# A change to a kernel

A Trainium2 kernel in raw Bass. Each change is traced through the code before it is run; then its result is given, and at the end why.

## The inputs

From the reference program:

~~~python
kernel_name = 'mk_macaron_d1_jaxref_r8_9af496'
~~~

The reference program's inputs, by name, type and shape:

~~~text
L0_attn_x: float32 [16, 256, 128]
L0_attn_W_in: float32 [256, 128]
L0_attn_conv_w: float32 [128, 1, 5]
L0_attn_conv_b: float32 [128]
L0_attn_a_param: float32 [128]
L0_attn_W_out: float32 [128, 128]
L0_attn_ln_w: float32 [128]
L0_attn_ln_b: float32 [128]
L0_ffn_router_weight: float32 [32, 128]
L0_ffn_router_bias: float32 [32]
L0_ffn_gate_w: float32 [32, 64, 128]
L0_ffn_up_w: float32 [32, 64, 128]
L0_ffn_down_w: float32 [32, 128, 64]
L0_ffn_shared_gate_w: float32 [128, 128]
L0_ffn_shared_up_w: float32 [128, 128]
L0_ffn_shared_down_w: float32 [128, 128]
~~~

## The kernel

This version passes the check below. Parts that the changes do not touch are left out, as marked.

~~~python
from contextlib import ExitStack
import concourse.bass as bass
from concourse import mybir
F32 = mybir.dt.float32
F32R = mybir.dt.float32r
I32 = mybir.dt.int32
ALU = mybir.AluOpType
ACT = mybir.ActivationFunctionType
AX = mybir.AxisListType
P = 128
SEQS, SEQ = 16, 256
BLK = 512
NBLK = SEQS * SEQ // BLK
TT = BLK // P
SB = BLK // SEQ
E, I = 32, 64
NPAIR = E * I // P
NT = NPAIR + 1
NG, PG = 4, E // 4
GTOP, TOP = 2, 4
SCALE = 2.5
K = 5
PADK = K // 2
EPS = 1e-5
FAR, GONE = -2.0e38, -3.0e38
LAG = 3
AHEAD = 4
ORDER = [(1, b) for b in range(AHEAD)] + [f for b in range(NBLK - AHEAD) for f in ((4, b), (1, b + AHEAD))]
ORDER += [(4, b) for b in range(NBLK - AHEAD, NBLK)]
RING = 4
BANKS = 2
NBATCH = 14
EARLY = 2
WARM = 14
BATCHES = (0, NBATCH - 1) + tuple(range(1, NBATCH - 1))
BY_SCALAR = range(3, 6)
LOWS_BEHIND = (6, 7, 8, 9)
LATE = 10
LATE_TILES = (1, 3, 5, 7)
FIRST_LATE_TILE = 13
def lows_by_vector(n):
    return sum(i not in BY_SCALAR for i in range(n))
def pair_tile(q):
    return 4 + 12 * (q // 4) + q % 4
SHARED = 52
def gate_tile(j):
    return pair_tile(j - 1) if j else SHARED
def up_tile(j):
    return gate_tile(j) + (4 if j else 1)
def down_tile(j):
    return gate_tile(j) + (8 if j else 2)
CHUNKS = ((0, 2), (2, 4), (4, 8), (8, 12), (12, 16))
def chunk_of(q):
    return next(c for c, (lo, hi) in enumerate(CHUNKS) if lo <= q < hi)
WIN_G, WIN_V, WOUT, WROUTER = 0, 1, 2, 3
class Steps:
    def __init__(self, engine, sem, base):
        self.engine, self.sem, self.base, self.n = engine, sem, base, 0
    def done(self, instruction):
        instruction.then_inc(self.sem, 1)
        self.n += 1
    def wait(self):
        self.engine.wait_ge(self.sem, self.base + self.n)
def macaron_kernel(nc, x, W_in, conv_w, conv_b, a_param, W_out, ln_w, ln_b, router_w, router_b,
# ... lines 65 to 67 left out
    with ExitStack() as ctx:
        def sb(name, shape, dt=F32):
            return ctx.enter_context(nc.sbuf_tensor(name, shape, dt))
        def psum(name):
            return ctx.enter_context(nc.psum_tensor(name, [P, BLK], F32))
        def sem(name):
            return ctx.enter_context(nc.semaphore(name))
# ... lines 75 to 81 left out
        side_te = side_td[:, :, 0:E]
        raw = sb("raw", [P, NPAIR * 4, P])
        wb = raw[:, :, :].rearrange("p (q c) d -> p q (c d)", q=NPAIR)
        wT_hbm = nc.dram_tensor("wT_hbm", [E, BLK], F32, kind="Internal").ap()
        wt_hi = sb("wt_hi", [P, NBATCH * 4, P], F32R)
        wt_lo = sb("wt_lo", [P, NBATCH * 4, P], F32R)
        ident = sb("ident", [P, P])
        spread = [sb(f"spread{q}", [P, TT, P]) for q in range(EARLY)]
        neg_ident = sb("neg_ident", [P, P], F32R)
        zeros = sb("zeros", [P, P])
# ... lines 92 to 105 left out
        decay = sb("decay", [P, BLK])
        silu_sb = sb("silu_sb", [P, BLK])
        weighted = [sb("weighted0", [P, BLK]), sb("weighted1", [P, BLK])]
        hid = [sb(f"hid{n}", [P, BLK]) for n in range(RING)]
        hid_hi = [sb(f"hid_hi{n}", [P, BLK], F32R) for n in range(RING)]
        hid_lo = [sb(f"hid_lo{n}", [P, BLK], F32R) for n in range(RING)]
        LN = (1, 2, 3, 4)
# ... lines 113 to 122 left out
        def spare(k, b):
            return b % 2 == 1 and (k == 4 or k == 1 and b < AHEAD)
        def hi_of(k, b):
            return spare_xT[0][:, :] if spare(k, b) else xT_hi[k][:, :]
        def lo_of(k, b):
            return spare_xT[1][:, :] if spare(k, b) else xT_lo[k][:, :]
        x_ln = sb("x_ln", [P, TT, P])
        x_res = sb("x_res", [P, TT, P])
# ... lines 131 to 175 left out
        first_var = sem("first_var")
        first_normed = sem("first_normed")
        pool_const = sem("pool_const")
        dve_const = sem("dve_const")
        a_done = sem("a_done")
        w_transposed = sem("w_transposed")
        w_hi_done = sem("w_hi_done")
        w_lo_done = sem("w_lo_done")
        w_rest = sem("w_rest")
        w_lo_copied = sem("w_lo_copied")
        wT_stored = sem("wT_stored")
        early_spread = sem("early_spread")
        early_copied = sem("early_copied")
        wb_loaded = [sem(f"wb_loaded{c}") for c in range(len(CHUNKS))]
        gate_ready = sem("gate_ready")
        up_ready = sem("up_ready")
        silu_done = sem("silu_done")
        weighted_done = sem("weighted_done")
        hid_done = sem("hid_done")
        hid_hi_done = sem("hid_hi_done")
        hid_lo_done = sem("hid_lo_done")
        down_done = sem("down_done")
        ffn_copied = {k: sem(f"ffn_copied{k}") for k in (1, 4)}
        ffn_transposed = {k: sem(f"ffn_transposed{k}") for k in (1, 4)}
        ffn_added = {k: sem(f"ffn_added{k}") for k in (1, 4)}
        ln_stats = {k: sem(f"ln_stats{k}") for k in LN}
        ln_scale = {k: sem(f"ln_scale{k}") for k in LN}
        ln_normed = {k: sem(f"ln_normed{k}") for k in LN}
        xn_transposed = {k: sem(f"xn_transposed{k}") for k in (1, 2, 4)}
        xT_hi_done = {k: sem(f"xT_hi_done{k}") for k in (1, 2, 4)}
        xT_lo_done = {k: sem(f"xT_lo_done{k}") for k in (1, 2, 4)}
        logits_ready = {k: sem(f"logits_ready{k}") for k in (1, 4)}
        logit_silu_done = {k: sem(f"logit_silu_done{k}") for k in (1, 4)}
        route = {k: sem(f"route{k}") for k in (1, 4)}
        route_transposed = {k: sem(f"route_transposed{k}") for k in (1, 4)}
        wT_done = {k: sem(f"wT_done{k}") for k in (1, 4)}
        x_ln_loaded = sem("x_ln_loaded")
# ... lines 213 to 228 left out
        ROUTE = 26
        def at(table, b):
            return [(name, slot, b) for name, slot in table.items()]
        def even(first, last, n=ROUTE):
            return tuple(first + int(i * (last - first) * 2 / (n - 1) + 0.5) / 2 for i in range(n))
        ADD = {"copy ffn 1": 1, "transpose ffn 1": 4, "add ffn 1": 8.5}
        PROJECT = {"stats 2": 1.5, "meanvar 2": 2, "norm 2": 2, "normalise 2": 3, "transpose 2": 9, "xT high 2": 9,
# ... lines 236 to 239 left out
        PREPARE = {"transpose 1": 0, "xT high 1": 1, "xT low 1": 1, "router 1": 2, "silu logits 1": 3,
                   "route 1": even(2, 12), "weights 1": 13}
        MIXER = {"conv": (0, 0, 0, 0, 0.5, 1.5), "y high": 5, "y low": 5, "mixer out": 9, "mixer sum": 12.5,
# ... lines 243 to 245 left out
        OUTPUT = {"copy ffn 4": 2, "transpose ffn 4": 5, "halve ffn": 6, "add ffn 4": 7}
        NEXT = {"stats 1": 13.5, "meanvar 1": 15, "norm 1": 14, "normalise 1": 16}
        BEGIN = [
# ... lines 249 to 253 left out
            [
                ({"copy ffn 1": 2, "transpose ffn 1": 3, "add ffn 1": 5.5}, 0),
                ({"stats 2": 5.5, "meanvar 2": 5.5, "norm 2": 6, "normalise 2": 7, "transpose 2": 10, "xT high 2": 10,
                  "xT low 2": 10, "mixer gate": 11, "tanh gate": 11, "mixer value": 13, "copy value": 13,
                  "add ln_b": 16}, 0),
                ({"conv": (15, 15.5, 16.5, 16.5, None, None)}, 0),
                ({"transpose 1": 0, "xT high 1": 0, "xT low 1": 0, "router 1": 1, "silu logits 1": 3,
                  "route 1": even(2, 12), "weights 1": 14}, 2),
                ({"stats 1": 11, "meanvar 1": 14.5, "norm 1": 14, "normalise 1": 16}, 3),
            ],
            [
                ({"conv": (None, None, None, None, 0, 0), "y high": 0, "y low": 1, "mixer out": 6, "mixer sum": 6.5,
                  "stats 3": 6.5}, 0),
                ({"meanvar 3": 6.5, "norm 3": 7, "normalise 3": 8, "scale 3": 8, "x2": 9, "stats 4": 13,
# ... lines 268 to 275 left out
            [
                ({"transpose 4": 0, "xT high 4": 0, "xT low 4": 0.5, "router 4": 2, "silu logits 4": 4,
                  "route 4": even(2.5, 12.5), "weights 4": 15}, 0),
                ({"conv": (0, 0, 0, 0.5, 1.5, 2.5), "y high": 3, "y low": 3, "mixer out": 6, "mixer sum": 8,
                  "stats 3": 12}, 1),
                ({"copy ffn 1": 1, "transpose ffn 1": 4, "add ffn 1": 3.5}, 2),
# ... lines 282 to 284 left out
        END = [
            [
                ({"conv": (0.5, 1, 1.5, 2.5, 3.5, 4.5), "y high": 5, "y low": 4, "mixer out": 7, "mixer sum": 7.5,
                  "stats 3": 8.5}, 5),
                ({"meanvar 3": 10, "norm 3": 10, "normalise 3": 11, "scale 3": 11, "x2": 12, "stats 4": 14,
# ... lines 290 to 297 left out
            [
                ({"conv": (0, 0, 0.5, 0.5, 2.5, 3.5), "y high": 5, "y low": 5, "mixer out": 7, "mixer sum": 8,
                  "stats 3": 8.5}, 6),
                ({"meanvar 3": 10, "norm 3": 10, "normalise 3": 12, "scale 3": 12, "x2": 12, "stats 4": 14,
# ... lines 302 to 308 left out
                  "route 4": even(2.5, 12), "weights 4": 14}, 6),
                ({"copy ffn 4": 2, "transpose ffn 4": 5, "halve ffn": 5, "add ffn 4": 9}, 4),
                ({"stats 2": 0.5, "meanvar 2": 2, "norm 2": 0, "normalise 2": 2, "transpose 2": 9, "xT high 2": 9,
                  "xT low 2": 8.5, "mixer gate": 10, "tanh gate": 10, "mixer value": 11, "copy value": 12,
                  "add ln_b": 12}, 7),
                ({"conv": (13, 13.5, 14, 14.5, 15, 15.5), "y high": 16, "y low": 16}, 7),
            ],
            [
                ({"mixer out": 1, "mixer sum": 0.5, "stats 3": 1, "meanvar 3": 1, "norm 3": 1, "normalise 3": 2,
                  "scale 3": 2, "x2": 3, "stats 4": 4, "meanvar 4": 5, "norm 4": 5, "normalise 4": 7,
                  "transpose 4": 8, "xT high 4": 9, "xT low 4": 9, "router 4": 10, "silu logits 4": 11,
                  "route 4": even(10, 14), "weights 4": 15}, 7),
                ({"copy ffn 4": 1, "transpose ffn 4": 3, "halve ffn": 6, "add ffn 4": 6}, 5),
            ],
            [
                ({"copy ffn 4": 2, "transpose ffn 4": 7, "halve ffn": 7, "add ffn 4": 13}, 6),
            ],
        ]
        def steps_beside(k, b):
            u = ORDER.index((k, b))
            if u < len(BEGIN):
                return [step for table, block in BEGIN[u] for step in at(table, block)]
            if u >= len(ORDER) - len(END):
                return [step for table, block in END[u - len(ORDER)] for step in at(table, block)]
            if k == 1:
                return at(MIXER, b - 2) + at(ROUTE4, b - 3) + at(OUTPUT, b - 4) + at(NEXT, b + 1)
            return at(NORM4, b + 1) + at(PROJECT, b + 2) + at(ADD, b + 3) + at(PREPARE, b + 4)
        def due(steps, name, slot):
            return [b for step, when, b in steps if step == name and when == slot]
        def parts_due(steps, name, slot):
            return [(part, b) for step, when, b in steps if step == name
                    for part, part_slot in enumerate(when) if part_slot == slot]
        LOGITS_READ = 2
        MIX = K + 1
        block = ctx.enter_context(nc.Block())
        setup_banks = 2 * [gate_ps[0], gate_ps[1], mixed] + [gate_ps[1], up_ps[1], mixed, down_ps] + 4 * [mixed]
        rest_banks = {3: up_ps[0], 4: up_ps[1], 5: down_ps}
        early_bank = [side, routed]
        first_logits = up_ps[1][:, :].rearrange("p (t d) -> p t d", t=TT)[:, :, 0:E]
        def setup_bank(n):
            return setup_banks[n][:, :]
        def rest_bank(n):
            return rest_banks[n][:, :]
        def batch(t, i):
            return t[:, 4 * BATCHES[i]:4 * BATCHES[i] + 4, :].rearrange("p n c -> p (n c)")
        def first_tile(k, b):
            return ORDER.index((k, b)) * NT
        def first_pair(k, b):
            return ORDER.index((k, b)) * NPAIR
        FIRST_LOW_ON_VECTOR = len(ORDER) * NT - 2
        last_bank = [side, mixed]
        @block.sync
        def _(sp):
            def load_x_ln(b):
                if b > 0:
                    sp.wait_ge(ln_normed[1], b)
                sp.dma_start(x_ln[:, :, :], x_blk[b]).then_inc(x_ln_loaded, 16)
            def load_x_res(b):
                if b > 0:
                    sp.wait_ge(ffn_added[1], b)
                sp.dma_start(x_res[:, :, :], x_blk[b]).then_inc(x_res_loaded, 16)
            def broadcast_weights(k, b):
                u = ORDER.index((k, b))
                sp.wait_ge(wT_done[k], b + 1)
                if u > 0:
                    for c, loaded in enumerate(wb_loaded):
                        if c > 0 or u > 1:
                            sp.wait_ge(loaded, (u if c else u - 1) * 32)
                sp.dma_start(wT_hbm.rearrange("e (t p) -> (e t) p", t=TT), wT[k][:, :]).then_inc(wT_stored, 16)
                sp.wait_ge(wT_stored, u * 16 + 16)
                for c, (lo, hi) in enumerate(CHUNKS):
                    if u == 0 and hi == EARLY:
                        continue
                    if u == 0:
                        sp.wait_ge(w_transposed, min(hi + 1, NBATCH))
                        sp.wait_ge(w_rest, max(min(hi + 1, BY_SCALAR[-1] + 1) - BY_SCALAR[0], 1))
                    else:
                        sp.wait_ge(weighted_done, (u - 1) * NPAIR + hi)
                    for half in range(2):
                        rows = wT_hbm.rearrange("(q h) t -> h q t", h=2)[half, lo:hi, :]
                        sp.dma_start(wb[half * I:half * I + I, lo:hi, :], rows.partition_broadcast(I))\
                          .then_inc(wb_loaded[c], 16)
            def store(b):
                sp.wait_ge(ffn_added[4], b + 1)
                sp.dma_start(out_blk[b], x3[:, :, :]).then_inc(x3_free, 16)
            load_x_ln(0)
            sp.dma_start(raw[:, WIN_G:WOUT, :], W_in.rearrange("(n p) h -> p n h", p=P))\
              .then_inc(raw_loaded[0], 16)
            sp.dma_start(raw[:, WOUT, :], W_out).then_inc(raw_loaded[0], 16)
            sp.wait_ge(dve_const, 1)
            sp.dma_start(raw[0:E, WROUTER, :], router_w).then_inc(raw_loaded[0], 16)
            for n, w in enumerate((sh_gate, sh_up, sh_down)):
                sp.dma_start(raw[:, 52 + n, :], w).then_inc(raw_loaded[NBATCH - 1], 16)
            gate_v = gate_w.rearrange("e i h -> (e i) h").rearrange("(n p) h -> p n h", p=P)
            up_v = up_w.rearrange("e i h -> (e i) h").rearrange("(n p) h -> p n h", p=P)
            down_v = down_w.rearrange("e h i -> h e i")
            for q in range(4):
                for n, (tile, view) in enumerate(((gate_tile, gate_v), (up_tile, up_v))):
                    sp.dma_start(raw[:, tile(4 * q + 1):tile(4 * q + 1) + 4, :], view[:, 4 * q:4 * q + 4, :])\
                      .then_inc(raw_loaded[1 + 3 * q + n], 16)
                dst = raw[:, down_tile(4 * q + 1):down_tile(4 * q + 1) + 4, :]
                sp.dma_start(dst.rearrange("p n (e i) -> p (n e) i", e=2), down_v[:, 8 * q:8 * q + 8, :])\
                  .then_inc(raw_loaded[3 + 3 * q], 16)
                if q == 1:
# ... lines 413 to 415 left out
            for u, (k, m) in enumerate(ORDER):
                if k == 1 and m < AHEAD:
                    if m > 0:
                        load_x_res(m)
# ... lines 420 to 426 left out
                        load_x_ln(m + AHEAD + 1)
                elif m > NBLK - AHEAD:
                    store(m - 1)
                if u + 1 < len(ORDER):
                    broadcast_weights(*ORDER[u + 1])
            for half in range(2):
                sp.wait_ge(ffn_added[4], NBLK + half)
                rows = slice(2 * half, 2 * half + 2)
                sp.dma_start(out_blk[NBLK - 1][:, rows, :], x3[:, rows, :]).then_inc(x3_free, 16)
            sp.wait_ge(x3_free, 16 + 16 * (NBLK + 1))
        @block.gpsimd
        def _(pool):
            def hidden_low(k, b, j):
                n = first_tile(k, b) + j
                s = n % RING
                pool.wait_ge(hid_hi_done, n + 1)
                nc.gpsimd.tensor_tensor(hid_lo[s][:, :], hid[s][:, :], hid_hi[s][:, :].bitcast(F32), ALU.subtract)\
                  .then_inc(hid_lo_done, 1)
            def norm_scale(k, b):
                st = Steps(pool, ln_scale[k], b * 4)
                pool.wait_ge(ln_stats[k], b * 2 + 2)
                st.done(nc.gpsimd.tensor_tensor(neg_mean[k][:, :], zeros[:, 0:TT], meanvar[k][:, :, 0],
                                                ALU.subtract))
                st.done(nc.gpsimd.tensor_tensor(var_eps[k][:, :], meanvar[k][:, :, 1], eps[:, :], ALU.add))
                st.wait()
                st.done(nc.gpsimd.tensor_tensor(rstd[k][:, :], var_eps[k][:, :], neg_half[:, :], ALU.pow))
                st.wait()
                st.done(nc.gpsimd.tensor_tensor(shift[k][:, :], neg_mean[k][:, :], rstd[k][:, :], ALU.mult))
            def output_add(b):
                pool.wait_ge(halved_done, b + 1)
                pool.wait_ge(x3_free, 16 + b * 16)
                nc.gpsimd.tensor_tensor(x3[:, :, :], ffn_half[:, :, :], x2[b % 3][:, :, :], ALU.add)\
                  .then_inc(ffn_added[4], 1)
            def unit(k, m):
                steps = steps_beside(k, m)
                for j in range(NT):
                    for b in due(steps, "norm 3", j):
                        norm_scale(3, b)
                    for b in due(steps, "scale 3", j):
                        pool.wait_ge(ln_normed[3], b + 1)
                        nc.gpsimd.tensor_tensor(scaled[:, :, :], normed[3][:, :, :],
                                                lnw_b[:, :].unsqueeze(1).broadcast_to([P, TT, P]), ALU.mult)\
                          .then_inc(scaled_done, 1)
                    for b in due(steps, "x2", j):
                        pool.wait_ge(x1_b_done, b + 1)
                        pool.wait_ge(scaled_done, b + 1)
                        if b >= 3:
                            pool.wait_ge(ffn_added[4], b - 2)
                        nc.gpsimd.tensor_tensor(x2[b % 3][:, :, :], scaled[:, :, :], x1_b[:, :, :], ALU.add)\
                          .then_inc(x2_done, 1)
                    for b in due(steps, "add ffn 4", j):
                        output_add(b)
                    for b in due(steps, "norm 4", j):
                        norm_scale(4, b)
                    for b in due(steps, "norm 2", j):
                        norm_scale(2, b)
                    for b in due(steps, "add ln_b", j):
                        bc = lnb_b[:, :].unsqueeze(1).broadcast_to([P, TT, P])
                        if b > 0:
                            pool.wait_ge(x2_done, b)
                        nc.gpsimd.tensor_tensor(x1_b[:, :, :], x1[b % 2][:, :, :], bc, ALU.add).then_inc(x1_b_done, 1)
                    for b in due(steps, "y low", j):
                        pool.wait_ge(y_hi_done, b + 1)
                        nc.gpsimd.tensor_tensor(y_lo[:, :], y[:, :], y_hi[:, :].bitcast(F32),
                                                ALU.subtract).then_inc(y_lo_done, 1)
                    for b in due(steps, "norm 1", j):
                        norm_scale(1, b)
                    if first_tile(k, m) + j < FIRST_LOW_ON_VECTOR:
                        hidden_low(k, m, j)
            const = Steps(pool, pool_const, 0)
            nc.gpsimd.memset(x3[:, 0, 0:1], 0.0).then_inc(x3_free, 16)
            const.done(nc.gpsimd.memset(zeros[:, :], 0.0))
            const.done(nc.gpsimd.memset(neg_half[:, :], -0.5))
            const.done(nc.gpsimd.memset(eps[:, :], EPS))
            const.wait()
            const.done(nc.gpsimd.affine_select(out=ident[:, :], in_=zeros[:, :], fill=1.0,
                                               compare_op=ALU.not_equal, base=0,
                                               pattern=[[-1, P]], channel_multiplier=1))
            assert const.n == 4
            pool.wait_ge(first_var, 1)
            nc.gpsimd.tensor_tensor(rstd[1][:, :], var_eps[1][:, :], neg_half[:, :], ALU.pow).then_inc(ln_scale[1], 4)
            const.done(nc.gpsimd.affine_select(
                out=beat_at[:, :, :], in_=zeros[:, 0:NG * NG].rearrange("p (g h) -> p g h", g=NG),
                fill=1e-37, compare_op=ALU.is_gt, base=0, pattern=[[1, NG], [-1, NG]], channel_multiplier=0))
            for q in range(EARLY):
                for t in range(TT):
                    const.done(nc.gpsimd.affine_select(
                        out=spread[q][:, t, :].rearrange("p (h i) -> p h i", h=2),
                        in_=zeros[:, :].rearrange("p (h i) -> p h i", h=2), fill=1.0, compare_op=ALU.not_equal,
                        base=-2 * TT * q - t, pattern=[[-TT, 2], [0, I]], channel_multiplier=1))
            assert const.n == 5 + EARLY * TT
            pool.wait_ge(vec_loaded, 16 * 2)
            for k, m in ORDER:
                unit(k, m)
        @block.scalar
        def _(act):
            def weight_high(i):
                act.wait_ge(w_transposed, i + 1)
                nc.scalar.activation(batch(wt_hi, i), setup_bank(i), ACT.Copy).then_inc(w_hi_done, 1)
            def weight_low(i):
                act.wait_ge(w_rest, i - BY_SCALAR[0] + 1)
                nc.scalar.activation(batch(wt_lo, i), rest_bank(i), ACT.Copy).then_inc(w_lo_copied, 1)
            def silu_tile(k, b, j):
                n = first_tile(k, b) + j
                act.wait_ge(gate_ready, n + 1)
                if j == 0 and n > 0:
                    act.wait_ge(hid_done, n - NT + 1)
                bank = gate_ps[n % BANKS]
                nc.scalar.activation(bank[:, :] if j else silu_sb[:, :], bank[:, :], ACT.Silu).then_inc(silu_done, 1)
            def hidden_high(k, b, j):
                n = first_tile(k, b) + j
                s = n % RING
                act.wait_ge(hid_done, n + 1)
                if n >= RING:
                    act.wait_ge(down_done, n - RING + 1)
                nc.scalar.activation(hid_hi[s][:, :], hid[s][:, :], ACT.Copy).then_inc(hid_hi_done, 1)
            def ffn_copy(k, b):
                act.wait_ge(down_done, first_tile(k, b) + NT)
                nc.scalar.activation(ffn_sb[k][:, :], down_ps[:, :], ACT.Copy).then_inc(ffn_copied[k], 1)
            def halve_ffn(b):
                act.wait_ge(ffn_transposed[4], b + 1)
                if b > 0:
                    act.wait_ge(ffn_added[4], b)
                nc.scalar.activation(ffn_half[:, :, :], side_td, ACT.Copy, scale=0.5).then_inc(halved_done, 1)
            def xT_high(k, b):
                act.wait_ge(xn_transposed[k], b + 1)
                nc.scalar.activation(hi_of(k, b), side[:, :], ACT.Copy).then_inc(xT_hi_done[k], 1)
            def silu_logits(k, b):
                act.wait_ge(route[k], b * ROUTE + 2)
                nc.scalar.activation(logit_silu[:, :, :], logit[:, :, :], ACT.Silu)\
                  .then_inc(logit_silu_done[k], 1)
            def wT_copy(k, b):
                act.wait_ge(route_transposed[k], b + 1)
                u = ORDER.index((k, b))
                if u > 0:
                    act.wait_ge(wT_stored, u * 16)
                nc.scalar.activation(wT[k][:, :], side[:, 0:P], ACT.Copy).then_inc(wT_done[k], 1)
            def normalise(k, b, src):
                act.wait_ge(ln_scale[k], b * 4 + 4)
                if k == 2 and b > 0:
                    act.wait_ge(res_done, b)
                for t in range(TT):
                    last = nc.scalar.activation(normed[k][:, t, :], src[:, t, :], ACT.Identity,
                                                bias=shift[k][:, t:t + 1], scale=rstd[k][:, t:t + 1])
                last.then_inc(ln_normed[k], 1)
            def unit(k, m, before):
                steps = steps_beside(k, m)
                for j in range(NT):
                    if before is not None or j > 0:
                        silu_tile(k, m, j)
                    if before is None and j - 1 in LATE_TILES:
                        weight_high(LATE + LATE_TILES.index(j - 1))
                    if j == 0:
                        if before is not None:
                            hidden_high(*before, NT - 1)
                    else:
                        hidden_high(k, m, j - 1)
                    for b in due(steps, "normalise 3", j):
# ... lines 585 to 631 left out
            act.wait_ge(pool_const, 1)
            nc.scalar.activation(silu_sb[:, 0:1], zeros[:, 0:1], ACT.Silu)
            act.dma_start(bias_b[:, :], router_b.partition_broadcast(P)).then_inc(bias_loaded, 16)
            act.dma_start(a_raw[:, :], a_param.unsqueeze(1)).then_inc(taps_loaded, 16)
# ... lines 636 to 639 left out
            for i in range(LATE):
# ... lines 641 to 651 left out
                if i == 2:
                    silu_logits(1, 0)
            for q in range(EARLY):
                act.wait_ge(early_spread, q + 1)
                nc.scalar.activation(wb[:, q, :], early_bank[q][:, :], ACT.Copy).then_inc(early_copied, 1)
            for u, (k, m) in enumerate(ORDER):
                unit(k, m, ORDER[u - 1] if u else None)
            hidden_high(4, NBLK - 1, NT - 1)
            act.wait_ge(down_done, len(ORDER) * NT)
            for half in range(2):
                cols = slice(half * SEQ, half * SEQ + SEQ)
                nc.scalar.activation(ffn_sb[4][:, cols], down_ps[:, cols], ACT.Copy).then_inc(ffn_copied[4], 1)
        @block.vector
        def _(dve):
            V = nc.vector
            def weight_low(i):
                dve.wait_ge(w_hi_done, i + 1)
                V.tensor_tensor(batch(wt_lo, i), setup_bank(i), batch(wt_hi, i).bitcast(F32),
                                ALU.subtract).then_inc(w_lo_done, 1)
            def weigh_tile(k, b, j):
                n = first_tile(k, b) + j
                dve.wait_ge(silu_done, n + 1)
                u = n // NT
                if u == 0 and j <= EARLY:
                    dve.wait_ge(early_copied, j)
                else:
                    dve.wait_ge(wb_loaded[chunk_of(j - 1)], u * 32 if j <= EARLY else u * 32 + 32)
                V.tensor_tensor(weighted[j % 2][:, :], gate_ps[n % BANKS][:, :], wb[:, j - 1, :], ALU.mult)\
                 .then_inc(weighted_done, 1)
            def hidden_tile(k, b, j):
                n = first_tile(k, b) + j
                dve.wait_ge(up_ready, n + 1)
                if j:
                    dve.wait_ge(weighted_done, first_pair(k, b) + j)
                else:
                    dve.wait_ge(silu_done, n + 1)
                if n >= RING:
                    dve.wait_ge(hid_lo_done, n - RING + 1)
                factor = weighted[j % 2] if j else silu_sb
                V.tensor_tensor(hid[n % RING][:, :], factor[:, :], up_ps[n % BANKS][:, :], ALU.mult)\
                 .then_inc(hid_done, 1)
            def last_hidden_low(n):
                s = n % RING
                dve.wait_ge(hid_hi_done, n + 1)
                if n == FIRST_LOW_ON_VECTOR:
                    dve.wait_ge(hid_lo_done, n)
                V.tensor_tensor(hid_lo[s][:, :], hid[s][:, :], hid_hi[s][:, :].bitcast(F32), ALU.subtract)\
                 .then_inc(hid_lo_done, 1)
            def norm_stats(k, src):
                for t in range(TT):
                    last = V.bn_stats(stats[k][:, t, :], src[:, t, :])
                last.then_inc(ln_stats[k], 1)
            def norm_meanvar(k, b):
                dve.wait_ge(ln_stats[k], b * 2 + 1)
                V.memset(hold[:, k:k + 1], 0.0)
                for t in range(TT):
                    last = V.bn_aggr(meanvar[k][:, t, :], stats[k][:, t, :])
                last.then_inc(ln_stats[k], 1)
            def xT_low(k, b):
                dve.wait_ge(xT_hi_done[k], b + 1)
                V.tensor_tensor(lo_of(k, b), side[:, :], hi_of(k, b).bitcast(F32), ALU.subtract)\
                 .then_inc(xT_lo_done[k], 1)
            def by_group(t):
                return t[:, :, :].rearrange("p t (g c) -> p t g c", g=NG)
            def per_group(t):
                return t[:, :].rearrange("p (t g) -> p t g", t=TT)
            def over_group(t):
                return per_group(t).unsqueeze(3).broadcast_to([P, TT, NG, PG])
            def route_step(k, b, st, n):
                logits = first_logits if (k, b) == ORDER[0] else side_te
                if n == 0:
                    dve.wait_ge(logits_ready[k], b + 1)
                    return st.done(V.tensor_scalar(tiny[:, :, :], logits, -1e-9, 1e-8, ALU.is_ge, ALU.mult))
                if n == 3:
                    dve.wait_ge(logit_silu_done[k], b + 1)
# ... lines 727 to 731 left out
                elif n == 3:
                    st.done(V.tensor_tensor(score[:, :, :], logit_silu[:, :, :], logit_inv[:, :, :], ALU.mult))
                elif n == 4:
                    st.done(V.tensor_tensor(biased[:, :, :], score[:, :, :],
                                            bias_b[:, :].unsqueeze(1).broadcast_to([P, TT, E]), ALU.add))
                elif n == 5:
                    st.done(V.tensor_reduce(per_group(best1), by_group(biased), AX.X, ALU.max))
                elif n == 6:
                    st.done(V.tensor_tensor(by_group(is_best), by_group(biased), over_group(best1), ALU.is_equal))
                elif n == 7:
                    st.done(V.scalar_tensor_tensor(others[:, :, :], is_best[:, :, :], FAR, biased[:, :, :],
                                                   ALU.mult, ALU.add))
                elif n == 8:
                    st.done(V.tensor_reduce(per_group(n_best), by_group(is_best), AX.X, ALU.add))
                elif n == 9:
                    st.done(V.tensor_reduce(per_group(best_other), by_group(others), AX.X, ALU.max))
                elif n == 10:
                    st.done(V.tensor_scalar(far_single[:, :], n_best[:, :], 1.5, FAR, ALU.is_lt, ALU.mult))
                elif n == 11:
                    st.done(V.tensor_tensor(best1_tied[:, :], far_single[:, :], best1[:, :], ALU.add))
                elif n == 12:
                    st.done(V.tensor_tensor(best2[:, :], best1_tied[:, :], best_other[:, :], ALU.max))
                elif n == 13:
                    st.done(V.tensor_tensor(gsum[:, :, :].rearrange("p t g -> p (t g)"), best1[:, :], best2[:, :],
# ... lines 756 to 767 left out
                elif n == 17:
                    st.done(V.tensor_scalar(gmask[:, :], grank[:, :], float(GTOP), -1.0, ALU.is_lt, ALU.mult))
                elif n == 18:
                    st.done(V.tensor_tensor(
# ... lines 772 to 774 left out
                elif n == 19:
                    V.memset(hold[:, 5:6], 0.0)
                    for t in range(TT):
                        last = V.max(top8[:, t, :], masked[:, t, 0:E])
                    st.done(last)
                elif n == 20:
# ... lines 781 to 786 left out
                elif n == 22:
                    st.done(V.scalar_tensor_tensor(chosen[:, :, 0:E], replaced[:, :, 0:E], (FAR + GONE) / 2,
                                                   score[:, :, :], ALU.is_lt, ALU.mult))
                elif n == 23:
                    st.done(V.tensor_reduce(wsum[:, :], chosen[:, :, :], AX.X, ALU.add))
# ... lines 792 to 798 left out
            def conv_tap(i, st, t):
                src = val_pad[:, :, t:t + SEQ]
                if t == 1:
                    dve.wait_ge(first_tap_done, i + 1)
                else:
                    st.wait()
                st.done(V.scalar_tensor_tensor(conv, src, taps_half[:, t:t + 1], conv, ALU.mult, ALU.add))
            def gate_value(i, st):
                dve.wait_ge(mix_gate_done, i + 1)
                st.wait()
                st.done(V.scalar_tensor_tensor(conv, gate_t[:, :].rearrange("p (s t) -> p s t", s=SB), 1.0, conv,
                                               ALU.add, ALU.mult))
            def recur(i, st):
                st.wait()
                if i > 0:
                    dve.wait_ge(y_lo_done, i)
                st.done(V.tensor_tensor_scan(y[:, :], decay[:, :], mixed[:, :], 0.0, ALU.mult, ALU.add))
                assert st.n == MIX
            def chain_at(sem, b, length, part):
                st = Steps(dve, sem, b * length)
                st.n = part
                return st
# ... lines 821 to 864 left out
            def constants():
                dve.wait_ge(taps_loaded, 16 * 3)
                const.done(V.tensor_scalar(taps_half[:, :], taps[:, :], 0.5, None, ALU.mult))
                const.done(V.tensor_scalar(cbias_half[:, :], cbias[:, :], 0.5, None, ALU.mult))
                dve.wait_ge(a_done, 1)
                const.wait()
                const.done(V.tensor_scalar(decay[:, :], ones[:, :], a_tanh[:, 0:1], None, ALU.mult))
                const.wait()
                const.done(V.memset(decay[:, :].rearrange("p (s t) -> p s t", s=SB)[:, :, 0:1], 0.0))
                const.wait()
            def unit(k, m):
                steps = steps_beside(k, m)
                for j in range(NT):
                    if j > 0:
                        weigh_tile(k, m, j)
                    beside(j, steps)
                    if (k, m) == ORDER[0] and j - 1 in LATE_TILES:
                        weight_low(LATE + LATE_TILES.index(j - 1))
                    hidden_tile(k, m, j)
                    if first_tile(k, m) + j > FIRST_LOW_ON_VECTOR:
                        last_hidden_low(first_tile(k, m) + j - 1)
                    if (k, m) == ORDER[0] and j == 0:
                        for n in LOWS_BEHIND[2:]:
                            weight_low(n)
# ... lines 889 to 895 left out
            dve.wait_ge(pool_const, 4)
            const.done(V.tensor_scalar(neg_ident[:, :], ident[:, :], -1.0, None, ALU.mult))
            dve.wait_ge(x_ln_loaded, 16)
            norm_stats(1, x_ln)
            norm_meanvar(1, 0)
            dve.wait_ge(ln_stats[1], 2)
            V.tensor_scalar(var_eps[1][:, :], meanvar[1][:, :, 1], EPS, None, ALU.add).then_inc(first_var, 1)
            dve.wait_ge(ln_scale[1], 4)
            for t in range(TT):
                V.tensor_scalar(normed[1][:, t, :], x_ln[:, t, :], meanvar[1][:, t, 0:1], rstd[1][:, t:t + 1],
                                ALU.subtract, ALU.mult).then_inc(first_normed if t < TT - 1 else ln_normed[1], 1)
            weight_low(0)
            xT_low(1, 0)
# ... lines 909 to 920 left out
            for k, m in ORDER:
                unit(k, m)
            last_hidden_low(len(ORDER) * NT - 1)
            dve.wait_ge(x3_free, 16 + (NBLK - 1) * 16)
            for half in range(2):
# ... lines 926 to 928 left out
                V.scalar_tensor_tensor(x3[:, rows, :], last_td[:, rows, :], 0.5, x2[(NBLK - 1) % 3][:, rows, :],
                                       ALU.mult, ALU.add).then_inc(ffn_added[4], 1)
        @block.tensor
        def _(pe):
            def product(dst, w, moving_hi, moving_lo, w_lo, start, stop):
                nc.tensor.matmul(dst, w, moving_hi, start=start, stop=False)
                nc.tensor.matmul(dst, w, moving_lo, start=False, stop=False)
                return nc.tensor.matmul(dst, w_lo, moving_hi, start=False, stop=stop)
            def weights_rest(n):
                pe.wait_ge(w_hi_done, n + 1)
                for t in range(4):
                    tile = min(4 * BATCHES[n] + t, down_tile(0))
                    nc.tensor.matmul(rest_bank(n)[:, t * P:(t + 1) * P], raw[:, tile, :], ident[:, :],
                                     is_transpose=True, start=t == 0, stop=False)
                nc.tensor.matmul(rest_bank(n), neg_ident[:, :],
                                 batch(wt_hi, n), start=False, stop=True).then_inc(w_rest, 1)
# ... lines 945 to 947 left out
                if n in (3, 4, 5):
                    pe.wait_ge(w_lo_done, lows_by_vector(n - 2))
                elif n == 6:
                    pe.wait_ge(w_hi_done, 5)
                elif n == 7:
                    pe.wait_ge(w_lo_copied, 2)
                elif n == 8:
                    pe.wait_ge(w_hi_done, 6)
                elif n == 9:
                    pe.wait_ge(w_lo_copied, 3)
                elif n >= LATE:
                    pe.wait_ge(w_lo_done, lows_by_vector(n))
                for t in range(4):
                    last = nc.tensor.transpose(setup_bank(n)[:, t * P:(t + 1) * P],
                                               raw[:, min(4 * b + t, down_tile(0)), :], ident[:, :])
                last.then_inc(w_transposed, 1)
            def bank_free(n):
                before = n - BANKS
                if before >= 0 and before % NT == 0:
                    pe.wait_ge(silu_done, before + 1)
                elif before >= 0:
                    pe.wait_ge(weighted_done, before // NT * NPAIR + before % NT)
            def up_tiles(k, b, j):
                n = first_tile(k, b) + j
                s = n % BANKS
                g, u = gate_tile(j), up_tile(j)
                bank_free(n)
                product(gate_ps[s][:, :], wt_hi[:, g, :], hi_of(k, b), lo_of(k, b), wt_lo[:, g, :],
                        True, True).then_inc(gate_ready, 1)
                if n >= BANKS:
                    pe.wait_ge(hid_done, n - BANKS + 1)
                product(up_ps[s][:, :], wt_hi[:, u, :], hi_of(k, b), lo_of(k, b), wt_lo[:, u, :],
                        True, True).then_inc(up_ready, 1)
            def down(k, b, j):
                n = first_tile(k, b) + j
                s = n % RING
                w = down_tile(j)
                if j == 0 and n > 0:
                    before = ORDER[n // NT - 1]
                    pe.wait_ge(ffn_copied[before[0]], before[1] + 1)
                pe.wait_ge(hid_hi_done, n + 1)
                nc.tensor.matmul(down_ps[:, :], wt_hi[:, w, :], hid_hi[s][:, :], start=(j == 0), stop=False)
                nc.tensor.matmul(down_ps[:, :], wt_lo[:, w, :], hid_hi[s][:, :], start=False, stop=False)
                pe.wait_ge(hid_lo_done, n + 1)
                nc.tensor.matmul(down_ps[:, :], wt_hi[:, w, :], hid_lo[s][:, :], start=False,
                                 stop=(j == NT - 1)).then_inc(down_done, 1)
            def transpose4(src, done):
                for t in range(TT):
                    last = nc.tensor.transpose(side[:, t * P:(t + 1) * P], src(t), ident[:, :])
                last.then_inc(done, 1)
            def transpose_norm(k, b):
                pe.wait_ge(ln_normed[k], b + 1)
                transpose4(lambda t: normed[k][:, t, :], xn_transposed[k])
            def transpose_ffn(k, b):
                pe.wait_ge(ffn_copied[k], b + 1)
                transpose4(lambda t: ffn_sb[k][:, t * P:(t + 1) * P], ffn_transposed[k])
            def router(k, b):
                pe.wait_ge(xT_lo_done[k], b + 1)
                w_hi, w_lo = wt_hi[:, WROUTER, 0:E], wt_lo[:, WROUTER, 0:E]
                for t in range(TT):
                    rows = slice(t * P, (t + 1) * P)
                    x_hi, x_lo = hi_of(k, b)[:, rows], lo_of(k, b)[:, rows]
                    nc.tensor.matmul(side_te[:, t, :], x_hi, w_hi, start=True, stop=False)
                    nc.tensor.matmul(side_te[:, t, :], x_hi, w_lo, start=False, stop=False)
                    last = nc.tensor.matmul(side_te[:, t, :], x_lo, w_hi, start=False, stop=True)
                last.then_inc(logits_ready[k], 1)
# ... lines 1014 to 1026 left out
            def transpose_route(k, b):
                pe.wait_ge(route[k], b * ROUTE + ROUTE)
                nc.tensor.transpose(side[:, 0:P], w_tok[:, :, :].rearrange("p e t -> p (e t)"), ident[:, :])\
                  .then_inc(route_transposed[k], 1)
            def mixer_out(b):
                for t in range(TT):
                    rows = slice(t * P, (t + 1) * P)
                    nc.tensor.matmul(side[:, rows], y_hi[:, rows], wt_hi[:, WOUT, :], start=True, stop=False)
                    nc.tensor.matmul(side[:, rows], y_hi[:, rows], wt_lo[:, WOUT, :], start=False, stop=False)
                    last = nc.tensor.matmul(side[:, rows], y_lo[:, rows], wt_hi[:, WOUT, :],
                                            start=False, stop=True)
                last.then_inc(mix_out_ready, 1)
            def unit(k, m, before, side_read):
                steps = steps_beside(k, m)
                pe.wait_ge(xT_lo_done[k], m + 1)
                for j in range(NT):
                    if before is None and j == 9:
                        pe.wait_ge(w_lo_done, lows_by_vector(LATE + 1))
                    if before is None and j == FIRST_LATE_TILE:
                        pe.wait_ge(w_lo_done, lows_by_vector(NBATCH))
                    if before is not None or j > 0:
                        up_tiles(k, m, j)
                    if before is None and j in LATE_TILES:
                        weights(LATE + LATE_TILES.index(j))
                    if j < LAG and before is not None:
                        down(*before, NT - LAG + j)
                    if j == LAG + 1:
                        if before is None:
                            pe.wait_ge(w_lo_done, lows_by_vector(LATE))
                        down(k, m, 0)
# ... lines 1057 to 1125 left out
            for i in range(3, LATE):
# ... lines 1127 to 1135 left out
                if i == 8:
# ... lines 1137 to 1139 left out
                    up_tiles(1, 0, 0)
            pe.wait_ge(pool_const, 5 + EARLY * TT)
            pe.wait_ge(wT_done[1], 1)
            for q in range(EARLY):
# ... lines 1144 to 1161 left out
_INS = ["L0_attn_x", "L0_attn_W_in", "L0_attn_conv_w", "L0_attn_conv_b", "L0_attn_a_param", "L0_attn_W_out",
        "L0_attn_ln_w", "L0_attn_ln_b", "L0_ffn_router_weight", "L0_ffn_router_bias", "L0_ffn_gate_w",
        "L0_ffn_up_w", "L0_ffn_down_w", "L0_ffn_shared_gate_w", "L0_ffn_shared_up_w", "L0_ffn_shared_down_w"]
def kernel(**inputs):
# ... lines 1166 to 1170 left out
    for name in _INS:
        a = np.ascontiguousarray(inputs[name])
        arrays[f"in_{name}"] = a
        args.append(nc.dram_tensor(f"in_{name}", a.shape, mybir.dt.from_np(a.dtype), kind="ExternalInput").ap())
    shape = arrays["in_L0_attn_x"].shape
    out = nc.dram_tensor("out_x", shape, F32, kind="ExternalOutput").ap()
# ... lines 1177 to 1180 left out
~~~

## The check

Each version is built for the chip and then run in the instruction-level simulator with its race detector on. The run must end, and the outputs must be finite and agree with the reference within bounds. A version can fail by a data race, a semaphore race, a deadlock, NaN or inf, wrong values, a read of memory that it has not written, or a refusal by the build. The simulator fills memory that was never written with NaN and refuses most reads of bytes that still belong to an earlier tile.

## Change 1, to the kernel above

~~~diff
--- before.py
+++ after.py
@@ -36,6 +36,7 @@
 BY_SCALAR = range(3, 6)
 LOWS_BEHIND = (6, 7, 8, 9)
 LATE = 10
+BY_POOL = {14: (10, 12, 14)}
 LATE_TILES = (1, 3, 5, 7)
 FIRST_LATE_TILE = 13
 def lows_by_vector(n):
@@ -191,6 +192,7 @@
         up_ready = sem("up_ready")
         silu_done = sem("silu_done")
         weighted_done = sem("weighted_done")
+        pool_weighted = sem("pool_weighted")
         hid_done = sem("hid_done")
         hid_hi_done = sem("hid_hi_done")
         hid_lo_done = sem("hid_lo_done")
@@ -324,6 +326,12 @@
                 ({"copy ffn 4": 2, "transpose ffn 4": 7, "halve ffn": 7, "add ffn 4": 13}, 6),
             ],
         ]
+        def by_pool(n):
+            return n % NT in BY_POOL.get(n // NT, ())
+        def pairs_by_pool(i):
+            return sum(by_pool(p // NPAIR * NT + p % NPAIR + 1) for p in range(i))
+        def last_by_pool(n):
+            return max((i for i in range(n) if by_pool(i)), default=None)
         def steps_beside(k, b):
             u = ORDER.index((k, b))
             if u < len(BEGIN):
@@ -383,7 +391,10 @@
                         sp.wait_ge(w_transposed, min(hi + 1, NBATCH))
                         sp.wait_ge(w_rest, max(min(hi + 1, BY_SCALAR[-1] + 1) - BY_SCALAR[0], 1))
                     else:
-                        sp.wait_ge(weighted_done, (u - 1) * NPAIR + hi)
+                        pairs = (u - 1) * NPAIR + hi
+                        sp.wait_ge(weighted_done, pairs - pairs_by_pool(pairs))
+                        if pairs_by_pool(pairs):
+                            sp.wait_ge(pool_weighted, pairs_by_pool(pairs))
                     for half in range(2):
                         rows = wT_hbm.rearrange("(q h) t -> h q t", h=2)[half, lo:hi, :]
                         sp.dma_start(wb[half * I:half * I + I, lo:hi, :], rows.partition_broadcast(I))\
@@ -442,6 +453,13 @@
                 pool.wait_ge(hid_hi_done, n + 1)
                 nc.gpsimd.tensor_tensor(hid_lo[s][:, :], hid[s][:, :], hid_hi[s][:, :].bitcast(F32), ALU.subtract)\
                   .then_inc(hid_lo_done, 1)
+            def weigh_tile(k, b, j):
+                n = first_tile(k, b) + j
+                pool.wait_ge(silu_done, n + 1)
+                pool.wait_ge(wb_loaded[chunk_of(j - 1)], n // NT * 32 if j <= EARLY else n // NT * 32 + 32)
+                pool.wait_ge(hid_done, n - 1)
+                nc.gpsimd.tensor_tensor(weighted[j % 2][:, :], silu_sb[:, :], wb[:, j - 1, :], ALU.mult)\
+                  .then_inc(pool_weighted, 1)
             def norm_scale(k, b):
                 st = Steps(pool, ln_scale[k], b * 4)
                 pool.wait_ge(ln_stats[k], b * 2 + 2)
@@ -491,6 +509,8 @@
                                                 ALU.subtract).then_inc(y_lo_done, 1)
                     for b in due(steps, "norm 1", j):
                         norm_scale(1, b)
+                    if j + 1 < NT and by_pool(first_tile(k, m) + j + 1):
+                        weigh_tile(k, m, j + 1)
                     if first_tile(k, m) + j < FIRST_LOW_ON_VECTOR:
                         hidden_low(k, m, j)
             const = Steps(pool, pool_const, 0)
@@ -531,8 +551,14 @@
                 act.wait_ge(gate_ready, n + 1)
                 if j == 0 and n > 0:
                     act.wait_ge(hid_done, n - NT + 1)
+                if (j == 0 or by_pool(n)) and last_by_pool(n) is not None:
+                    i = last_by_pool(n)
+                    act.wait_ge(pool_weighted, pairs_by_pool(i // NT * NPAIR + i % NT))
+                if by_pool(n):
+                    act.wait_ge(hid_done, n - j + 1)
                 bank = gate_ps[n % BANKS]
-                nc.scalar.activation(bank[:, :] if j else silu_sb[:, :], bank[:, :], ACT.Silu).then_inc(silu_done, 1)
+                nc.scalar.activation(silu_sb[:, :] if j == 0 or by_pool(n) else bank[:, :], bank[:, :],
+                                     ACT.Silu).then_inc(silu_done, 1)
             def hidden_high(k, b, j):
                 n = first_tile(k, b) + j
                 s = n % RING
@@ -670,6 +696,8 @@
                                 ALU.subtract).then_inc(w_lo_done, 1)
             def weigh_tile(k, b, j):
                 n = first_tile(k, b) + j
+                if by_pool(n):
+                    return
                 dve.wait_ge(silu_done, n + 1)
                 u = n // NT
                 if u == 0 and j <= EARLY:
@@ -682,7 +710,11 @@
                 n = first_tile(k, b) + j
                 dve.wait_ge(up_ready, n + 1)
                 if j:
-                    dve.wait_ge(weighted_done, first_pair(k, b) + j)
+                    if by_pool(n):
+                        dve.wait_ge(pool_weighted, pairs_by_pool(first_pair(k, b) + j))
+                    else:
+                        pairs = first_pair(k, b) + j
+                        dve.wait_ge(weighted_done, pairs - pairs_by_pool(pairs))
                 else:
                     dve.wait_ge(silu_done, n + 1)
                 if n >= RING:
@@ -963,10 +995,11 @@
                 last.then_inc(w_transposed, 1)
             def bank_free(n):
                 before = n - BANKS
-                if before >= 0 and before % NT == 0:
+                if before >= 0 and (before % NT == 0 or by_pool(before)):
                     pe.wait_ge(silu_done, before + 1)
                 elif before >= 0:
-                    pe.wait_ge(weighted_done, before // NT * NPAIR + before % NT)
+                    pairs = before // NT * NPAIR + before % NT
+                    pe.wait_ge(weighted_done, pairs - pairs_by_pool(pairs))
             def up_tiles(k, b, j):
                 n = first_tile(k, b) + j
                 s = n % BANKS
~~~

### Trace

1. The hunks, in order.
- `BY_POOL = {14: (10, 12, 14)}`: a new table, unit index to tile numbers.
- `pool_weighted`: one new semaphore.
- `by_pool`, `pairs_by_pool`, `last_by_pool`: helpers on tile number n and pair number.
- `broadcast_weights`: the wait before a `wb` chunk is overwritten is split over two semaphores.
- gpsimd `weigh_tile`: writes `weighted[j % 2]`, reads `silu_sb` and `wb`, increments `pool_weighted`.
- gpsimd `unit`: calls it for tile j+1 in slot j, before `hidden_low(k, m, j)`.
- scalar `silu_tile`: pool tiles go to `silu_sb`, with new waits.
- vector `weigh_tile`: skips pool tiles.
- vector `hidden_tile`: waits on the semaphore that applies.
- tensor `bank_free`: pool tiles free the gate bank on `silu_done`; other counts are reduced.

2. Which tiles are these? NBLK = 16*256/512 = 8, so ORDER has 4 + 8 + 4 = 16 entries. Unit 14 is (4, 6) and unit 15 is (4, 7). With NT = 17, unit 14 covers n = 238..254. The pool tiles are n = 248, 250, 252, all j even, so `weighted[0]`; n is even, so `gate_ps[0]`. `pairs_by_pool(i)` counts p = 233, 235, 237 below i, since p = 14*16 + j - 1.

3. Are the operands legal on gpsimd? `weighted`, `silu_sb` and `wb` (a view of `raw`) all come from `sb(...)`, F32, 128 x 512. The Trainium skill's PSUM page says GpSimd can never touch PSUM. That is met: the silu result, which other tiles with j > 0 leave in `gate_ps`, goes to `silu_sb` for these three.

4. Does each pool read see its data? For n = 248 the pool waits `silu_done` >= 249. Scalar increments it once per tile in order, so the 249th is tile 248's write of `silu_sb`. For `wb`, j = 10 uses `chunk_of(9)` = 3 and waits 14*32 + 32 = 480, which is fifteen units of two DMAs at 16. For j = 12, pair 11 is chunk 3 again; for j = 14, pair 13 is chunk 4, also 480. Could unit 15's increments fill that count early? Before unit 15's broadcast sp waits `loaded` >= 15*32 = 480 on these chunks. Closed.

5. Is `weighted[0]` free when the pool writes? `pool.wait_ge(hid_done, n - 1)` gives 247 for n = 248, so tiles 0..246 are done. Tile 246 is j = 8, the last user of slot 0, and vector's write there precedes its read. For n = 250 the count 249 covers tile 248; for 252 the count 251 covers tile 250. The next vector write into slot 0 is j = 16 (n = 254), issued behind `hidden_tile` 252, which waited for the pool's third product. That write against the vector reads of slot 0 before tile 252's is separated by tile 253's waits: tile 254's `silu_done` needs `gate_ready` 255, and PE's preceding up product of tile 253 needs `hid_done` 252. The read by tile 252 itself is covered through scalar: `hidden_high` of tile 252 waits `hid_done` 253 before silu 254 is issued, and vector's write waits for that silu with `silu_done` 255. Closed.

6. Is `silu_sb` overwritten too early? At n = 248 `last_by_pool(248)` is None, so only `hid_done` >= 248 - 10 + 1 = 239 is waited: tile 238, vector's only reader this unit, is done. At n = 250 the last is 248: `pairs_by_pool(224 + 10)` = 1, so pool's read has finished. At 252 the last is 250: `pairs_by_pool(236)` = 2. At n = 255, unit 15's j = 0, the last is 252: `pairs_by_pool(238)` = 3, plus `hid_done` 239. Earlier units see None, and their j = 0 wait is unaltered. No writer is unordered.

7. The gate bank. PE's up_tiles(250) calls `bank_free`: before = 248 is a pool tile, so `silu_done` >= 249. Scalar's read of the bank is complete, and vector no longer reads it. The same holds at 252 and 254. For n = 251, before = 249: pairs = 224 + 11 = 235, less 1, gives 234. Vector's count after tile 249 is 235 products less the skipped one, 234. For n = 256, before = 254: 240 - 3 = 237, exactly reached after tile 254.

8. Vector's own counts. Tile 248 waits `pool_weighted` >= `pairs_by_pool(234)` = 1; 250 waits 2; 252 waits 3. Tile 249 waits 235 - 1 = 234. Unit 15, j = 1: 241 - 3 = 238. All are reachable. Each of the two semaphores has one incrementing engine, so no count can be met by another source.

9. The broadcast for unit 15. Chunk (8, 12): pairs = 236, two by pool, so `weighted_done` >= 234 and `pool_weighted` >= 2. That covers j = 1..12, including pool tiles 10 and 12. Chunk (12, 16): 237 and 3. Chunk (4, 8): 232, none by pool. For u <= 14 pairs never exceeds 224, so nothing alters there. The DMA cannot overwrite `wb` under pool's read.

10. Can the pool block itself? In slot 9 it waits for silu 248 before running hidden_low(247). Silu 248 needs gate 248 from PE. That product needs vector's weigh 246, while the up product behind it needs `hid_done` 247. PE lags by 3, so before up_tiles(248) it has issued down of j = 6 (n = 244), needing hid_lo 245. Pool has already issued lows through 246. Scalar reaches silu 248 after hidden_high(246), which needs `down_done` 243. None of these needs hidden_low(247). Vector's hidden 247 needs hid_lo 244, and hidden 248 needs 245. No cycle.

11. Slots 11 and 13 likewise. Silu 250 needs up_tiles(250), behind down of n = 246, with hid_lo 247 already produced in slot 8. Its wait for pool product 1 was met two slots earlier. Vector's hidden 250 waits hid_lo 247 and product 2. In slot 13 silu 252 needs product 2; the pool then runs hidden_low(251). The circle stays open.

12. Do side steps close one? END[-2] places unit 14's pool work at slots 1 to 6 (norm 3, scale 3, x2, norm 4, add ffn 4), all ahead of slot 9. Scalar's "xT high 4" at 9 and "silu logits 4" at 11 depend on PE and vector steps, with the router at 10 behind a down of n = 245. None needs a delayed low. The bodies of `beside` and parts of `unit` are left out, so any wait inside them cannot be settled.

13. Edge cases: `last_by_pool(0)` has `default=None`; `hidden_low` still stops at 270, far beyond 252. Space: no new buffer, one semaphore.

14. The riskiest new access is scalar's rewriting of `silu_sb` while the pool may still read it. `act.wait_ge(pool_weighted, pairs_by_pool(i // NT * NPAIR + i % NT))` closes it with counts 1, 2, 3. The wb overwrite is closed by the split wait in `broadcast_weights`. No printed line leaves a race, a wrong count or a cycle, so the forecast is a pass, with the unseen bodies as the remaining doubt.

Verdict before the run: it passes the check (chance of passing: 90 in 100).

### Result

The version passed the check.

## Why change 1 passed

A near version failed with a semaphore race:

~~~text
SemaphoreRace: Pool (I-1331) increments semaphore 138:weighted_done from 233 to 234 and is not ordered after DVE (I-6442)'s wait for it >= 233, which can be met by DVE (I-6437) (incremented it to 233) and also by this update: on hardware the wait may pass after either.
~~~

From that version to this one (the hunks that bear on the fault; 3 others are left out):

~~~diff
--- before.py
+++ after.py
@@ -193,4 +193,5 @@
         silu_done = sem("silu_done")
         weighted_done = sem("weighted_done")
+        pool_weighted = sem("pool_weighted")
         hid_done = sem("hid_done")
         hid_hi_done = sem("hid_hi_done")
@@ -328,4 +329,6 @@
         def by_pool(n):
             return n % NT in BY_POOL.get(n // NT, ())
+        def pairs_by_pool(i):
+            return sum(by_pool(p // NPAIR * NT + p % NPAIR + 1) for p in range(i))
         def last_by_pool(n):
             return max((i for i in range(n) if by_pool(i)), default=None)
@@ -454,5 +460,5 @@
                 pool.wait_ge(hid_done, n - 1)
                 nc.gpsimd.tensor_tensor(weighted[j % 2][:, :], silu_sb[:, :], wb[:, j - 1, :], ALU.mult)\
-                  .then_inc(weighted_done, 1)
+                  .then_inc(pool_weighted, 1)
             def norm_scale(k, b):
                 st = Steps(pool, ln_scale[k], b * 4)
@@ -705,5 +711,9 @@
                 dve.wait_ge(up_ready, n + 1)
                 if j:
-                    dve.wait_ge(weighted_done, first_pair(k, b) + j)
+                    if by_pool(n):
+                        dve.wait_ge(pool_weighted, pairs_by_pool(first_pair(k, b) + j))
+                    else:
+                        pairs = first_pair(k, b) + j
+                        dve.wait_ge(weighted_done, pairs - pairs_by_pool(pairs))
                 else:
                     dve.wait_ge(silu_done, n + 1)
~~~

The easiest break is counting products made by two engines. Pool makes tiles 248, 250 and 252. Its waits, `silu_done` >= 249 and `hid_done` >= 247 for tile 248, do not include vector's product for tile 247.

In the near version Pool ended with `.then_inc(weighted_done, 1)`, and `hidden_tile` waited on the shared count: `dve.wait_ge(weighted_done, first_pair(k, b) + j)`. For tile 247 (j = 9) that is 224 + 9 = 233. The message says that wait could be met by DVE (I-6437) and also by Pool (I-1331), which takes the count from 233 to 234. Likely these are the vector product of tile 247 and Pool's of tile 248. Had Pool's come first, 233 would not have meant that `weighted[1]` was written (not run).

Here `.then_inc(pool_weighted, 1)` leaves `weighted_done` to vector alone. Each wait on `weighted_done` subtracts `pairs_by_pool(pairs)`: tile 247 still waits 233, tile 248 waits `pool_weighted` >= 1, and tile 249 waits 235 - 1 = 234. The deciding rule comes from the message: an increment that a wait did not count, but that can also meet it, must be ordered after the wait or after the increments that it counted.

On a chip. No chip run of this version is shown, and a pass in the simulator leaves that open.

The trace in hindsight. The forecast was right. Step 8 decided it: one incrementing engine for each semaphore, with counts 1, 2, 3, 234 and 238, which recount correctly.

Step 5's `hid_done` 252 covers tiles through 251 only, so the read by tile 252 rests there on the `hid_done` 253 of `hidden_high`, as the step goes on to say. The lag in steps 10 and 11 and the router order in step 12 rest partly on left-out lines of `unit`.

The pass settles step 12's doubt for the simulator: no deadlock and no race there. Step 14 ranked the `silu_sb` rewrite as riskiest, while the near run broke at the shared count, which step 8 had closed.

To carry over. When some of one engine's products move to a second engine, check whether both still increment one counting semaphore. If an increment that a wait does not count is ordered neither after that wait nor after the increments it counts, give each engine its own semaphore and recount every wait, including those of the buffer-reuse consumers.
